# A change to a kernel

A Trainium2 kernel in raw Bass. Each change is traced through the code before it is run; then its result is given, and at the end why.

## The inputs

From the reference program:

~~~python
kernel_name = 'mk_vit_tower_d2_tok_img512_r4_e273f9'
~~~

The reference program's inputs, by name, type and shape:

~~~text
x: float32 [128, 2, 104, 104]
L0_tok_gamma: float32 [10, 104, 104]
L0_tok_beta: float32 [10, 104, 104]
L0_tok_W: float32 [128, 10, 8, 8]
L0_tok_b: float32 [128]
L0_attn_positions: float32 [256, 128]
L0_attn_scales: float32 [256]
L0_attn_values: float32 [256, 128]
L0_attn_W_out: float32 [128, 128]
L0_attn_b_out: float32 [128]
L0_ffn_weight: float32 [128, 128]
L1_ffn_router_w: float32 [64, 128]
L1_ffn_bias: float32 [64]
L1_ffn_shared_w_gate: float32 [2, 64, 128]
L1_ffn_shared_w_up: float32 [2, 64, 128]
L1_ffn_shared_w_down: float32 [2, 128, 64]
L1_ffn_w_gate: float32 [64, 64, 128]
L1_ffn_w_up: float32 [64, 64, 128]
L1_ffn_w_down: float32 [64, 128, 64]
~~~

## The kernel

This version passes the check below. Parts that the changes do not touch are left out, as marked.

~~~python
from contextlib import ExitStack
import concourse.bass as bass
from concourse import mybir
ALU = mybir.AluOpType
ACT = mybir.ActivationFunctionType
AX = mybir.AxisListType
F32 = mybir.dt.float32
BF16 = mybir.dt.bfloat16
I32 = mybir.dt.int32
U32 = mybir.dt.uint32
RMAX = bass.bass_isa.ReduceOp.max
B, CH, S, PATCH, HP = 128, 2, 104, 8, 4
NI = S // PATCH
T = NI * NI
D = 128
NCTX = 5
K = CH * PATCH * PATCH
N = B * T
TG = 4
GA = -(-T // TG)
NN = 256
LN_EPS, TOK_EPS = 1e-5, 1e-7
FP8_MAX = 448.0
NPIX = float(2 * NCTX * S * S)
NPAD = NPIX - 2.0 * (S * S + 4 * (S - HP) ** 2)
ROUND = 1.5 * 2.0 ** 20
MINEXP = 2.0 ** -6
TINY = 1e-30
SCALE = 1.0 / 512.0 ** 0.5
NE, F, TOPK = 64, 64, 6
CAP = int(N * TOPK * 2.0 / NE)
CR = -(-CAP // 128) * 128 + 128
ZR = NE * CR
XI = D
XG = XI + 8
XD = XG + TOPK
XW = XD + TOPK
NY = T * TOPK
OUTSIDE = float(2 ** 20)
BIG = 1e30
HALF = (128, T - 128)
GSTEPS = ((0, 32), (32, GA))
EARLY = TG * GSTEPS[0][1]
M0 = (TOPK * EARLY - NE + 1) // TG * TG
NT = -(-(TOPK * T + NE - 1) // TG) * TG
Q0, NQ = M0 // TG, NT // TG
QS = -(-(TOPK * EARLY + NE) // TG)
SUMS = QS + 10
KEPT = 7
def after(eng, sem, value):
    if not isinstance(value, int) or value > 0:
        eng.wait_ge(sem, value)
def stretch(eng, begin, end, lo, hi, period, do):
    a, b = max(begin, lo), min(end, hi)
    a, b = a + -a % period, b - b % period
    if b - a < 2 * period:
        a = b = end
    for s in range(begin, a):
        do(s // period, s % period)
    if b > a:
        with eng.Fori(a // period, b // period) as i:
            for u in range(period):
                do(i, u)
    for s in range(b, end):
        do(s // period, s % period)
def do_parts(parts, first, stop, slots, period, i, u):
    for lag, fn in parts:
        g = period * i + (u - lag)
        if not isinstance(g, int) or first <= g < stop:
            fn(g, (u - lag) % slots, (period // slots) * i + (u - lag) // slots)
def pipeline(eng, first, stop, parts, slots=2, begin=None, end=None):
    longest = max(lag for lag, _ in parts)
    begin = first if begin is None else begin
# ... lines 74 to 85 left out
            if not isinstance(s, int) or start <= s < start + EVERY * sums_stop:
                do_parts(sums, 0, GSTEPS[0][1], 2, period // EVERY, i, c)
        do_parts(parts, 0, stop, slots, period, i, u)
    stretch(eng, begin, end, start + EVERY * (max(lag for lag, _ in sums) + 2),
            min(stop - 1, start + EVERY * min(sums_stop, GSTEPS[0][1])), period, do)
def place_of(r, late):
    return late + 3 * (r // 2) + 2 * (r % 2)
def braid(eng, begin, end, late, parts, r_first, r_stop):
    nb, period = B // 2, 6
    def do(i, u):
        third, m = (u - late) % 3, (u - late) // 3
        c = 2 * m + (third == 2)
        for kind, lag, fn in parts:
            if kind == 'b':
                g = period * i + (u - lag)
                if not isinstance(g, int) or 0 <= g < nb:
                    fn(g, (u - lag) % 2, 3 * i + (u - lag) // 2)
            elif third != 1:
                g = 4 * i + (c - lag)
                if not isinstance(g, int) or r_first <= g < r_stop:
                    fn(g, (c - lag) % 4, i + (c - lag) // 4)
    longest = max([lag for kind, lag, fn in parts if kind == 'r'])
    stretch(eng, begin, end, place_of(max(r_first + longest, 4 + longest), late), min(nb, place_of(r_stop, late)),
            period, do)
def halves(fn):
    return lambda g, slot, rnd: fn(g, slot % 2, 2 * rnd + slot // 2)
def tiles_of(g, total=T):
    return min(TG, total - TG * g) if isinstance(g, int) else TG
def build(nc, io):
    def dram(name, shape):
        return nc.dram_tensor(name, shape, F32, kind="Internal").ap()
# ... lines 117 to 125 stand in the diff
            return c.enter_context(nc.sbuf_tensor(name, shape, dt))
        def sem(name):
            return ctx.enter_context(nc.semaphore(name))
        bank = [ctx.enter_context(nc.psum_tensor(f"bank{i}", [128, 512], F32)) for i in range(4)]
        wide = [ctx.enter_context(nc.psum_tensor(f"wide{i}", [128, 1024], F32)) for i in range(2)]
        ident = sb("ident", [128, 128])
        identb = sb("identb", [128, 128], BF16)
        ones = sb("ones", [128, 128])
        onesb = sb("onesb", [128, 128], BF16)
        before = sb("before", [128, 128])
        beforeb = sb("beforeb", [128, 128], BF16)
        eps_ln = sb("eps_ln", [128, 1])
        tenth = sb("tenth", [128, 1])
        wq = sb("wq", [128, 128], BF16)
        fscale = sb("fscale", [128, 4])
        mur = sb("mur", [128, B, 2, 2])
        front(nc, io, sb, bank, wide, dict(
            ident=ident, identb=identb, ones=ones, onesb=onesb, before=before, beforeb=beforeb,
            eps_ln=eps_ln, tenth=tenth, wq=wq, fscale=fscale, mur=mur), h1d, gbd, ytk)
        back(nc, io, sb, sem, bank, wide, dict(
            ident=ident, identb=identb, ones=ones, onesb=onesb, before=before, beforeb=beforeb,
            wq=wq, fscale=fscale, mur=mur, eps_ln=eps_ln), h1d, h3d, h4d, xed, ytk, out)
def front(nc, io, sb0, bank, wide, c, h1d, gbd, ytk):
    used = []
    def sem(name):
        used.append(nc.alloc_semaphore(name=name))
        return used[-1]
    with ExitStack() as ctx:
        def sb(name, shape, dt=F32):
            return sb0(name, shape, dt, ctx)
        ident, ones, onesb = c["ident"], c["ones"], c["onesb"]
# ... lines 157 to 180 left out
        mstdT = sb("mstdT", [18, 128], BF16)
        eps_tok = sb("eps_tok", [128, 1])
        tiny = sb("tiny", [128, 1])
        gbs = sb("gbs", [128, 2, 2, D])
        gparts = sb("gparts", [128, 2, 6, D], BF16)
        xs = sb("xs", [128, 2, TG, NCTX, 128])
        weff = sb("weff", [128, 2, TG, NCTX, 128])
        gbx = sb("gbx", [18, 2, TG * D], BF16)
        bst = sb("bst", [128, TG, 6])
        mv = sb("mv", [128, 2, TG, 2])
        std = sb("std", [128, 2, TG])
        rs0 = sb("rs0", [128, 2, TG])
        vr = sb("vr", [128, TG])
        xsq = sb("xsq", [128, 2, TG])
        xh = sb("xh", [128, 2, TG, D])
        xT = sb("xT", [128, TG, D])
        big = sb("big", [128, 6 * TG * NN])
        d2, lnr, rr = (big[:, i * TG * NN:(i + 1) * TG * NN].rearrange("p (j n) -> p j n", j=TG) for i in range(3))
        lg = big[:, 3 * TG * NN:5 * TG * NN].rearrange("p (s j n) -> p s j n", s=2, j=TG)
        mn = sb("mn", [128, 2, TG])
        zz = sb("zz", [128, 2, TG])
        rz = sb("rz", [128, TG])
        eT = big[:, 5 * TG * NN:6 * TG * NN].rearrange("p (j d) -> p j d", d=128)
        bst1 = sb("bst1", [128, TG, 6])
        mvs = sb("mvs", [128, TG, 2])
        mv1 = sb("mv1", [128, T, 2])
        hmax = sb("hmax", [128, T])
        hmin = sb("hmin", [128, T])
        hstd = sb("hstd", [128, T])
        am = sb("am", [128, 8])
        am2 = sb("am2", [128, 2])
# ... lines 212 to 218 stand in the diff
        s_w = sem("s_w")
        s_first = sem("s_first")
        s_gpart = sem("s_gpart")
        s_pq = sem("s_pq")
        s_const = sem("s_const")
        s_fix = sem("s_fix")
        s_vc = sem("s_vc")
        s_sq = sem("s_sq")
        s_sh = sem("s_sh")
        s_var = sem("s_var")
        s_mstd = sem("s_mstd")
        s_mT = sem("s_mT")
        s_gb = sem("s_gb")
        s_gbs = sem("s_gbs")
        s_gbo = sem("s_gbo")
        s_psq = sem("s_psq")
        s_psp = sem("s_psp")
        s_ps3 = sem("s_ps3")
        s_v2 = sem("s_v2")
        def begin_sp(sp):
            w = CH * S * S // 4
            def image(i):
                sp.dma_start(H[:, i * w:(i + 1) * w], io["ximg"][:, i * w:(i + 1) * w]).then_inc(s_img[i], 16)
            image(0)
            for dst, src in ((w5, "w5"), (gam, "gam"), (bet, "bet")):
                sp.dma_start(dst[:, :, :], io[src]).then_inc(s_first, 16)
            sp.dma_start(tokb[:, :], io["tokb"]).then_inc(s_first, 16)
            for i in range(1, 4):
                image(i)
            for dst, src in ((post, "post"), (valt, "valt"), (wot, "wot"), (bout, "bout"), (wffn, "wffn")):
                sp.dma_start(dst[:, :], io[src]).then_inc(s_w, 16)
# ... lines 250 to 261 left out
        def constants(g):
# ... lines 263 to 274 left out
            g.affine_select(out=ident[:, :], in_=ident[:, :], compare_op=ALU.not_equal, fill=1.0, base=0,
                            pattern=[[-1, 128]], channel_multiplier=1).then_inc(s_fix, 1)
            g.affine_select(out=c["before"][:, :], in_=c["before"][:, :], compare_op=ALU.is_ge, fill=1.0,
                            base=0, pattern=[[-1, 128]], channel_multiplier=1).then_inc(s_fix, 1)
# ... lines 279 to 301 left out
        def weigh(v, link, base, dst):
            link(v.tensor_reduce(part[:, 30:31], part[:, base:base + 4], AX.X, ALU.add))
            link(v.tensor_reduce(part[:, 31:32], part[:, base + 4:base + 8], AX.X, ALU.add))
            link(v.tensor_reduce(part[:, 32:33], part[:, base + 8:base + 12], AX.X, ALU.add))
# ... lines 306 to 309 left out
            def link(ins):
                count[0] += 1
                ins.then_inc(s_vc, 1)
                v.wait_ge(s_vc, count[0])
# ... lines 314 to 444 left out
        with nc.Block() as block:
            @block.sync
            def _(sp):
                begin_sp(sp)
                def load_x(g, slot, rnd):
                    nj = tiles_of(g)
                    after(sp, conv_done, g - 1)
                    sp.dma_start(xs[:, slot, 0:nj, :, :], io["xcol"][:, bass.ds(TG * g, nj), :, :])\
                        .then_inc(xs_in[slot], 16)
                def load_gb(g, slot, rnd):
                    nj = tiles_of(g)
                    sp.dma_start(gbx[:, slot, 0:nj * D], gbd[:, bass.ds(TG * D * g, nj * D)])\
                        .then_inc(gb_in[slot], 16)
                def clear(g, slot, rnd):
                    nj = tiles_of(g)
                    sp.dma_start(ytz[:, bass.ds(TG * TOPK * D * g, nj * TOPK * D)].rearrange("p (j n) -> p j n", n=384),
                                 zeros[:, :].unsqueeze(1).to_broadcast([128, 2 * nj, 384])).then_inc(yt_zero, 16)
                def store(g, slot, rnd):
                    nj = tiles_of(g)
                    sp.wait_ge(h1_ready, g + 1)
                    sp.dma_start(h1d[:, bass.ds(TG * g, nj), :], tok[:, bass.ds(TG * g, nj), :])\
# ... lines 466 to 478 left out
            def _(p):
                constants(p)
                p.wait_ge(s_first, 64)
                def fold(g, slot, rnd):
                    nj = tiles_of(g)
                    after(p, conv_done, g - 1)
                    for j in range(nj):
                        for k0, k1 in ((0, 3), (3, NCTX)):
                            ins = p.tensor_tensor(
                                weff[:, slot, j, k0:k1, :], w5[:, k0:k1, :],
                                gam[:, bass.ds(TG * g + j, 1), k0:k1].rearrange("p o c -> p (o c)").unsqueeze(2)
# ... lines 490 to 572 left out
            def _(a):
                def copy_h0(g, slot, rnd):
                    a.wait_ge(conv_done, g + 1)
                    nj = tiles_of(g)
                    a.activation(tok[:, bass.ds(TG * g, nj), :], psY[slot][:, 0:nj * D].rearrange("p (j d) -> p j d", d=D),
# ... lines 578 to 634 left out
            def _(v):
# ... lines 636 to 644 left out
                def stats0(g, slot, rnd):
                    v.wait_ge(h0_ready, g + 1)
                    stats(lambda j: tok[:, bass.ds(TG * g + j, 1), :].rearrange("p o d -> p (o d)"), bst,
                          lambda j: mv[:, slot, j, :], tiles_of(g), bn0, mv0, g)
                def normalise0(g, slot, rnd):
# ... lines 650 to 652 left out
                    for j in range(nj):
                        last = v.tensor_scalar(xh[:, slot, j, :], tok[:, bass.ds(TG * g + j, 1), :].rearrange("p o d -> p (o d)"),
                                               mv[:, slot, j, 0:1], rs0[:, slot, j:j + 1], ALU.subtract, ALU.mult)
                    last.then_inc(xh_ready, 1)
                    v.scalar_tensor_tensor(vr[:, 0:nj], mv[:, slot, 0:nj, 1], float(D), rs0[:, slot, 0:nj],
# ... lines 658 to 674 left out
                def residual(g, slot, rnd):
# ... lines 676 to 680 left out
                    for j in range(nj):
                        t = tok[:, bass.ds(TG * g + j, 1), :].rearrange("p o d -> p (o d)")
                        last = v.scalar_tensor_tensor(t, psO[:, j * D:(j + 1) * D], rz[:, j:j + 1], t, ALU.mult, ALU.add)
                    last.then_inc(h1_ready, 1)
                def stats1(g, slot, rnd):
                    nj = tiles_of(g)
                    v.wait_ge(h1_ready, g + 1)
                    here = tok[:, bass.ds(TG * g, nj), :]
                    v.tensor_reduce(hmax[:, bass.ds(TG * g, nj)], here, AX.X, ALU.max)
                    v.tensor_reduce(hmin[:, bass.ds(TG * g, nj)], here, AX.X, ALU.min)
                    stats(lambda j: tok[:, bass.ds(TG * g + j, 1), :].rearrange("p o d -> p (o d)"), bst1,
                          lambda j: mvs[:, j, :], nj, bn1, mvs_ready, g)
                    v.wait_ge(mvs_ready, g + 1)
                    v.tensor_reduce(mv1[:, bass.ds(TG * g, nj), :], mvs[:, 0:nj, :].unsqueeze(3), AX.X, ALU.max)\
# ... lines 695 to 700 left out
                def link(ins):
                    count[0] += 1
                    ins.then_inc(s_vf, 1)
                    v.wait_ge(s_vf, count[0])
# ... lines 705 to 737 left out
def quantise(v, link, src, scale, tmp, mag, dst):
    link(v.tensor_scalar(tmp, src, scale, FP8_MAX, ALU.mult, ALU.min))
    link(v.tensor_scalar(mag.bitcast(I32), tmp.bitcast(I32), 0x7F800000, None, ALU.bitwise_and))
# ... lines 741 to 743 left out
def back(nc, io, sb0, sem, bank, wide, c, h1d, h3d, h4d, xed, ytk, out):
    ident, identb, ones, onesb = c["ident"], c["identb"], c["ones"], c["onesb"]
    before, beforeb, wq, fscale, mur = c["before"], c["beforeb"], c["wq"], c["fscale"], c["mur"]
    NB = B // 2
    GR = GA
    ES = 4
    EI = 8
    C1 = GSTEPS[0][1]
    early = ExitStack()
    def sb(name, shape, dt=F32):
        return sb0(name, shape, dt)
    def sb_early(name, shape, dt=F32):
        return sb0(name, shape, dt, early)
    def entries(engine, table, first, count, top):
        return nc.values_load_multi_w_load_instructions(
            table[0:1, bass.ds(first, count)], engines=[engine], min_val=0, max_val=top,
            skip_runtime_bounds_check_because="the chip computes the table and keeps it within the bounds")[1]
    wgu = sb("wgu", [128, NE, 2 * F])
    wdt = sb("wdt", [F, NE, D])
    rwt = sb("rwt", [128, NE])
    rbias = sb("rbias", [128, NE])
    sgu = sb("sgu", [128, 4 * F])
    sdt = sb("sdt", [128, D])
    zrow = sb("zrow", [128, XW])
    h3s = sb("h3s", [128, 4, TG, D])
    xr = sb("xr", [128, 4, TG, XW])
    xri = xr[:, :, :, :].bitcast(U32)
    mask = sb("mask", [128, TG, NE], BF16)
    taken = sb("taken", [128, NE])
    taken1 = sb("taken1", [128, NE])
    first1 = sb("first1", [128, NE])
    h4 = sb("h4", [128, 2, TG, D])
    eiota = sb("eiota", [NE + 1, 2], I32)
    iiota = sb("iiota", [NE + 1, M0], I32)
    it = sb("it", [NE + 1, M0])
    itin = sb("itin", [NE + 1, M0])
    oh = sb("oh", [NE + 1, M0])
    col = sb("col", [NE + 1, 32])
    coli = sb("coli", [NE, 2], I32)
    firsti = sb("firsti", [128, NE], I32)
    tin = sb("tin", [1, NT], I32)
    texp = sb("texp", [1, NT], I32)
    ttail = sb("ttail", [1, NE], I32)
    texpb = sb("texpb", [128, NT])
    jki = sb("jki", [128, TG * TOPK], I32)
# ... lines 789 to 794 stand in the diff
    mrs = sb_early("mrs", [128, 2, 8])
    sdb = sb_early("sdb", [128, 4])
    rb = sb_early("rb", [128, 4])
    xq = sb_early("xq", [128, 4, D])
    qmag = sb_early("qmag", [128, 4, D])
    xqb = sb_early("xqb", [128, 4, D], BF16)
    xqT = sb_early("xqT", [128, 4, D], BF16)
    h2 = sb_early("h2", [128, 2, 4, D])
    bstc = sb_early("bstc", [128, 4, 6])
    mvc = sb_early("mvc", [128, 4, 2])
    xn = sb_early("xn", [128, 2, 4, D])
    zsum = sb_early("zsum", [128, 2, 4])
    xnT = sb_early("xnT", [128, 2, T + 1])
    e0 = sb_early("e0", [128, 2, T + 1])
    e1 = sb_early("e1", [128, 2, T + 1])
    rzb = sb_early("rzb", [128, 4])
    h3 = sb_early("h3", [128, 2, 4, D])
    bstd = sb_early("bstd", [128, TG, 6])
    mvd = sb_early("mvd", [128, TG, 2])
    rc = sb_early("rc", [128, TG])
    sdc = sb_early("sdc", [128, TG])
    x4T = sb_early("x4T", [128, TG, D])
    lo = sb_early("lo", [128, TG, NE + 2])
    lr = sb_early("lr", [128, TG, NE + 2])
    t8 = sb_early("t8", [128, TG, 8])
    top1 = sb_early("top1", [128, 2, TG])
    slotm = sb_early("slotm", [128, TG, NE])
    valid = sb_early("valid", [128, TG, NE])
    dest = sb_early("dest", [128, TG, NE])
    dk = sb_early("dk", [128, TG, 8])
    zk = sb_early("zk", [128, TG, TOPK])
    ex = sb_early("ex", [128, TG, NE])
    zz = sb_early("zz4", [128, TG])
    d6 = sb_early("d6", [128, TG, TOPK])
    e6 = sb_early("e6", [128, TG, TOPK])
# ... lines 830 to 836 left out
    xin = sb("xin", [128, ES, TG, XW])
    xini = xin[:, :, :, :].bitcast(U32)
    xeT = sb("xeT", [128, 2, TG, 128])
    the = sb("the", [128, 2, TG, F])
# ... lines 841 to 843 left out
    yo = sb("yo", [128, ES, TG, D])
    match = sb("match", [128, TG, TOPK])
    found = sb("found", [128, TG, 2, TOPK])
    gi = sb("gi", [128, EI, TG, 2])
    idxy = sb("idxy", [128, EI, TG], I32)
    yg = sb("yg", [128, 2, TG, TOPK, D])
# ... lines 850 to 852 left out
    for name in ("s_wt", "s_ws", "s_zr", "s_c", "upto_r", "s_c2", "s_h1",
# ... lines 854 to 860 left out
                 "xet_done", "xeT_r", "geu_done", "the_r", "ae_r", "hh_r", "ht_done", "hT_r", "dn_done", "match_r", "found_r", "gi_r", "idxy_r", "yo_r",
# ... lines 862 to 866 left out
    h4_out = [sem(f"h4_out{i}") for i in range(2)]
    scat = [sem(f"scat{i}") for i in range(4)]
    xin_in = [sem(f"xin_in{i}") for i in range(ES)]
    yo_out = [sem(f"yo_out{i}") for i in range(ES)]
    yg_in = [sem(f"yg_in{i}") for i in range(2)]
    h4_in = [sem(f"h4_in{i}") for i in range(2)]
    ot_out = [sem(f"ot_out{i}") for i in range(2)]
    pQT = bank[0][:, 0:256].bitcast(BF16)
    pF = bank[1]
    pX = (bank[0][:, 256:256 + T], bank[2][:, 2 * T:3 * T])
    pS0, pS1 = bank[2], bank[3]
    pP, rA = wide[0][:, 0:512], wide[0][:, 512:1024]
    rB, rC = wide[1][:, 0:512], wide[1][:, 512:1024]
    LATE = 5
    FILLED = 3
    WHOLE = (0, place_of(GA, LATE) + 1, LATE)
    CUT = place_of(GSTEPS[0][1], LATE) + 1
    eT_ = (bank[0], bank[2])
    eG = (bank[1], bank[3])
    eH = (wide[0][:, 0:512], wide[0][:, 512:1024])
    eO = (wide[1][:, 0:512], wide[1][:, 512:1024])
    SP, PE = mybir.EngineType.SP, mybir.EngineType.PE
    with nc.Block() as block:
        @block.gpsimd
        def _(p):
            p.memset(h1s[:, :, :, :], 0.0).then_inc(n["s_h1"], 1)
            p.memset(zrow[:, :], 0.0).then_inc(n["s_c"], 1)
            p.tensor_tensor(uptob[:, :], beforeb[:, :], identb[:, :], ALU.add).then_inc(n["upto_r"], 1)
            p.iota(jki[:, :], [[1, TG * TOPK]], base=-int(OUTSIDE), channel_multiplier=0)
            p.memset(lo[:, :, :], BIG)
            p.memset(taken[:, :], 0.0)
# ... lines 898 to 903 stand in the diff
                nj = tiles_of(g)
                p.wait_ge(n["row_r"], g + 1)
                p.wait_ge(n["goal_r"], g + 1)
                p.wait_ge(n["idx_r"], g + 1)
                p.nop(nofuse=True)
                for j in range(nj):
# ... lines 910 to 916 stand in the diff
                p.nop(nofuse=True)
# ... lines 918 to 924 stand in the diff
        @block.sync
        def _(sp):
            def load_h1(g, slot, rnd):
                after(sp, n["h2_r"], g - 1)
                src = h1d[bass.ds(2 * g, 2), :, :].rearrange("b t d -> t b d")
                sp.dma_start(h1s[:, slot, 0:4:2, :], src[0:HALF[0]]).then_inc(h1_in[slot], 16)
                sp.dma_start(h1s[0:HALF[1], slot, 1:4:2, :], src[HALF[0]:T]).then_inc(h1_in[slot], 16)
            def store_h3(g, slot, rnd):
                sp.wait_ge(n["h3_r"], g + 1)
                dst = h3d[bass.ds(2 * T * g, 2 * T), :].rearrange("(b t) d -> t b d", t=T)
                sp.dma_start(dst[0:HALF[0]], h3[:, slot, 0:4:2, :]).then_inc(h3_out[slot], 16)
                sp.dma_start(dst[HALF[0]:T], h3[0:HALF[1], slot, 1:4:2, :]).then_inc(h3_out[slot], 16)
            sp.wait_ge(n["s_h1"], 1)
            def load_h3(g, slot, rnd):
                nj = tiles_of(g)
                last = 3 * (slot // 2) + 2 + slot % 2
                for p in range(2):
                    stored = 3 * rnd + (last - p) // 2 + 1
                    sp.wait_ge(h3_out[p], 32 * (min(stored, NB // 2) if isinstance(stored, int) else stored))
                after(sp, n["h4_r"], g - 3)
                sp.dma_start(h3s[:, slot, 0:nj, :],
                             h3d[bass.ds(TG * 128 * g, nj * 128), :].rearrange("(p j) d -> p j d", p=128))\
                    .then_inc(h3_in[slot], 16)
            def store_h4(g, slot, rnd):
                nj = tiles_of(g)
                sp.wait_ge(n["h4_r"], g + 1)
                sp.dma_start(h4d[bass.ds(TG * 128 * g, nj * 128), :].rearrange("(p j) d -> p j d", p=128),
                             h4[:, slot, 0:nj, :]).then_inc(h4_out[slot], 16)
            def load_weights(g, slot, rnd):
                sp.dma_start(wgu[:, bass.ds(g, 1), :], io["wgu"][:, bass.ds(g, 1), :]).then_inc(n["s_wt"], 16)
                sp.dma_start(wdt[:, bass.ds(g, 1), :], io["wdt"][:, bass.ds(g, 1), :]).then_inc(n["s_wt"], 16)
            load_h1(0, 0, 0)
            load_h1(1, 1, 0)
            for dst, src in ((rwt, io["rwt"]), (sgu, io["sgu"]), (sdt, io["sdt"])):
                sp.dma_start(dst[:, :], src).then_inc(n["s_ws"], 16)
            sp.dma_start(rbias[:, :], io["rbias"].rearrange("o e -> (o e)").partition_broadcast(128)).then_inc(n["s_ws"], 16)
            sp.wait_ge(n["s_c"], 1)
            sp.dma_start(xed[ZR:ZR + 128, :], zrow[:, :]).then_inc(n["s_zr"], 16)
            braid(sp, 2, place_of(GR + 2, LATE) + 1, LATE,
                  [('b', 0, load_h1), ('b', 2, load_weights), ('b', 3, store_h3), ('r', 3, halves(store_h4)), ('r', 0, load_h3)], 0, GR)
            def load_rows(q, slot, rnd):
                rows = entries(SP, tin, TG * q, TG, ZR)
                after(sp, n["xet_done"], q - ES + 1)
                after(sp, n["found_r"], q - ES + 1)
                for j, row in enumerate(rows):
                    sp.dma_start(xin[:, slot, j, :], xed[bass.ds(row, 128), :]).then_inc(xin_in[slot], 16)
            def load_y(g, slot, rnd, kept=False):
# ... lines 972 to 978 stand in the diff
                sp.dma_start(h4s[:, slot, 0:nj, :],
                             h4d[bass.ds(TG * 128 * g, nj * 128), :].rearrange("(p j) d -> p j d", p=128))\
                    .then_inc(h4_in[slot], 16)
            def store_out(g, slot, rnd):
                nj = tiles_of(g)
                sp.wait_ge(n["ot_r"], g + 1)
                sp.dma_start(out[bass.ds(TG * 128 * g, nj * 128), :].rearrange("(p j) d -> p j d", p=128),
                             ot[:, slot, 0:nj, :]).then_inc(ot_out[slot], 16)
            def scattered_up_to(groups):
                for k in range(4):
                    sp.wait_ge(scat[k], 16 * TOPK * sum(tiles_of(g) for g in range(k, groups, 4)))
            def spread_up_to(stop):
                for k in range(ES):
                    sp.wait_ge(yo_out[k], 16 * TG * len(range(k, stop, ES)))
            sp.wait_ge(n["tab_ready"], 2)
            sp.wait_ge(n["s_zr"], 16)
            scattered_up_to(C1)
            rows = [(0, load_rows)]
            pipeline(sp, 0, NQ, rows, ES, end=2 * ES)
            def zero_tail(q, slot, rnd):
                row, = entries(SP, ttail, q - 2 * ES, 1, ZR - 128)
                sp.dma_start(xed[bass.ds(row, 128), :], zrow[:, :]).then_inc(n["tail_z"], 16)
            pipeline(sp, 0, NQ, rows + [(0, zero_tail)], ES, begin=2 * ES, end=2 * ES + NE)
            pipeline(sp, 0, NQ, rows, ES, begin=2 * ES + NE, end=Q0)
            sp.wait_ge(n["tail_z"], 16 * NE)
            scattered_up_to(GR)
            pipeline(sp, 0, NQ, rows, ES, begin=Q0, end=SUMS)
            spread_up_to(QS)
            sp.wait_ge(h4_out[0], 16 * (-(-GR // 2)))
            sp.wait_ge(h4_out[1], 16 * (GR // 2))
            move_sums = [(0, load_y), (2, store_out)]
            weave(sp, SUMS, NQ, NQ, rows, ES, SUMS, move_sums, NS)
# ... lines 1011 to 1022 left out
        def _(pe):
# ... lines 1024 to 1061 left out
            def turn_r(g, slot, rnd):
                pe.wait_ge(n["x4_r"], g + 1)
                after(pe, n["h4_r"], g)
                for j in range(tiles_of(g)):
                    last = pe.transpose(rA[:, j * 128:(j + 1) * 128], xr[:, slot, j, 0:D], ident[:, :])
# ... lines 1067 to 1109 left out
            def up(q, slot, rnd):
# ... lines 1111 to 1114 left out
                for j, e in enumerate(experts):
                    last = pe.matmul(eG[slot % 2][:, j * 128:(j + 1) * 128], xeT[:, slot % 2, j, :],
                                     wgu[:, bass.ds(e, 1), :].rearrange("p o f -> p (o f)"), start=True, stop=True)
# ... lines 1118 to 1125 left out
            def down(q, slot, rnd):
# ... lines 1127 to 1130 left out
                for j, e in enumerate(experts):
                    last = pe.matmul(eO[slot % 2][:, j * D:(j + 1) * D], hT[:, slot % 2, j, :],
                                     wdt[:, bass.ds(e, 1), :].rearrange("p o f -> p (o f)"), start=True, stop=True)
# ... lines 1134 to 1169 left out
            pipeline(pe, 0, NQ, [(0, turn_e), (1, up), (3, down), (2, turn_hh)], ES)
        @block.scalar
        def _(a):
# ... lines 1173 to 1192 left out
            def norm_q(g, slot, rnd):
                a.wait_ge(h1_in[slot], 32 * (rnd + 1))
                a.activation(mrs[:, slot, :], mur[:, bass.ds(2 * g, 2), :, :].rearrange("p i h m -> p (i h m)"), ACT.Copy)\
# ... lines 1196 to 1243 left out
            def copy_y(q, slot, rnd):
                a.wait_ge(n["dn_done"], q + 1)
                a.wait_ge(n["gi_r"], q + 1)
                if not isinstance(q, int) or q >= ES:
                    a.wait_ge(yo_out[slot % ES], 16 * TG * (2 * rnd + slot // ES))
                for j in range(TG):
                    last = a.activation(yo[:, slot % ES, j, :], eO[slot % 2][:, j * D:(j + 1) * D], ACT.Copy,
                                        scale=gi[:, slot, j, 0:1])
# ... lines 1252 to 1256 left out
        def _(v):
# ... lines 1258 to 1271 left out
            def quant(g, slot, rnd):
# ... lines 1273 to 1275 left out
                v.tensor_scalar(qmag[:, :, :].bitcast(I32), xq[:, :, :].bitcast(I32), 0x7F800000, None,
# ... lines 1277 to 1321 left out
            def norm(g, slot, rnd):
                nj = tiles_of(g)
                scattered(g, slot, rnd)
                for j in range(nj):
                    last = v.tensor_scalar(xr[:, slot, j, 0:D], h3s[:, slot, j, :], mvd[:, j, 0:1], rc[:, j:j + 1],
                                           ALU.subtract, ALU.mult)
                last.then_inc(n["x4_r"], 1)
            def scattered(g, slot, rnd):
                if not isinstance(g, int) or g >= 4:
                    v.wait_ge(scat[slot], 16 * TOPK * TG * rnd)
            def choose(g, slot, rnd):
# ... lines 1333 to 1349 left out
                v.tensor_tensor(d6[:, 0:nj, :], t8[:, 0:nj, 2:8],
                                top1[:, slot % 2, 0:nj].unsqueeze(2).to_broadcast([128, nj, TOPK]), ALU.add).then_inc(n["d6_r"], 1)
                v.wait_ge(n["rep_r"], g + 1)
                v.tensor_scalar(mask[:, 0:nj, :], lr[:, 0:nj, 0:NE], -BIG / 2, None, ALU.is_le).then_inc(n["mask_r"], 1)
            def silu_gate(g, slot, rnd):
                nj = tiles_of(g)
                v.wait_ge(n["th_r"], g + 1)
                after(v, n["hs_r"], g)
                v.scalar_tensor_tensor(sa[:, 0:nj, :], th[:, 0:nj, :], 1.0,
                                       rC[:, 0:nj * 128].rearrange("p (j f) -> p j f", j=nj), ALU.add, ALU.mult)\
                    .then_inc(n["sa_r"], 1)
            def silu_up(g, slot, rnd):
                nj = tiles_of(g)
                v.wait_ge(n["up_done"], g + 1)
                after(v, n["sh_done"], g)
                v.tensor_tensor(hs[:, 0:nj, :], sa[:, 0:nj, :], rC[:, 0:nj * 128].rearrange("p (j f) -> p j f", j=nj),
                                ALU.mult).then_inc(n["hs_r"], 1)
            def place(g, slot, rnd):
                nj = tiles_of(g)
                v.wait_ge(n["cum_done"], g + 1)
                after(v, n["taken_r"], g)
                v.tensor_tensor(slotm[:, 0:nj, :], rB[:, 256:256 + nj * NE].rearrange("p (j e) -> p j e", j=nj),
                                taken[:, :].unsqueeze(1).to_broadcast([128, nj, NE]), ALU.add).then_inc(n["slot_r"], 1)
                v.wait_ge(n["slot_r"], g + 1)
                v.tensor_tensor(taken[:, :], taken[:, :], rB[:, 0:NE], ALU.add).then_inc(n["taken_r"], 1)
                v.scalar_tensor_tensor(valid[:, 0:nj, :], slotm[:, 0:nj, :], float(CAP), mask[:, 0:nj, :],
                                       ALU.is_lt, ALU.mult).then_inc(n["valid_r"], 1)
                v.tensor_tensor(dest[:, 0:nj, :], slotm[:, 0:nj, :],
                                first1[:, :].unsqueeze(1).to_broadcast([128, nj, NE]), ALU.add).then_inc(n["dest0_r"], 1)
                v.wait_ge(n["dest0_r"], g + 1)
                v.wait_ge(n["valid_r"], g + 1)
                v.tensor_tensor(dest[:, 0:nj, :], dest[:, 0:nj, :], valid[:, 0:nj, :], ALU.mult).then_inc(n["dest_r"], 1)
                v.wait_ge(n["dest_r"], g + 1)
                v.nop(nofuse=True)
                for j in range(nj):
# ... lines 1385 to 1391 stand in the diff
                                       ALU.add, ALU.add).then_inc(n["idx_r"], 1)
            def denominator(g, slot, rnd):
                nj = tiles_of(g)
                v.wait_ge(n["ex_r"], g + 1)
                v.nop(nofuse=True)
                for j in range(nj):
                    last = v.max_index(xri[:, slot, j, XI:XI + 8], t8[:, j, :], lo[:, j, :])
                last.then_inc(n["which_r"], 1)
                v.wait_ge(n["e6_r"], g + 1)
                v.tensor_reduce(s6[:, 0:nj], e6[:, 0:nj, :], AX.X, ALU.add).then_inc(n["s6_r"], 1)
                v.wait_ge(n["s6_r"], g + 1)
                v.scalar_tensor_tensor(den[:, 0:nj], zz[:, 0:nj], 1e-9, s6[:, 0:nj], ALU.mult, ALU.add)\
                    .then_inc(n["den_r"], 1)
                v.wait_ge(n["den_r"], g + 1)
                v.reciprocal(rden[:, 0:nj], den[:, 0:nj]).then_inc(n["rden_r"], 1)
                v.tensor_scalar(xr[:, slot, 0:nj, XD:XW], jk[:, 0:nj, :], token[:, 0:1], None, ALU.add).then_inc(n["goal_r"], 1)
                v.wait_ge(n["goal_r"], g + 1)
                v.tensor_scalar(token[:, :], token[:, :], float(TG * TOPK), None, ALU.add).then_inc(n["token_r"], 1)
                v.wait_ge(n["rden_r"], g + 1)
                v.scalar_tensor_tensor(xr[:, slot, 0:nj, XG:XD], e6[:, 0:nj, :], 0.5,
                                       rden[:, 0:nj].unsqueeze(2).to_broadcast([128, nj, TOPK]), ALU.mult, ALU.mult)\
                    .then_inc(n["row_r"], 1)
            def shared_out(g, slot, rnd):
                nj = tiles_of(g)
                half, pairs = slot % 2, 2 * rnd + slot // 2
                v.wait_ge(n["sh_done"], g + 1)
                if not isinstance(g, int) or g >= 2:
                    v.wait_ge(h4_out[half], 16 * pairs)
                v.scalar_tensor_tensor(h4[:, half, 0:nj, :], rA[:, 0:nj * D].rearrange("p (j d) -> p j d", j=nj), 0.25,
                                       h3s[:, slot, 0:nj, :], ALU.mult, ALU.add).then_inc(n["h4_r"], 1)
            def link_to(name):
                count = [0]
                def link(ins):
                    count[0] += 1
                    ins.then_inc(n[name], 1)
                    v.wait_ge(n[name], count[0])
                return link
            link = link_to("s_c2")
            C = NE
            def constants():
                v.wait_ge(n["s_c"], 2)
                link(v.tensor_copy(col[:, 12:13], eiota[:, 0:1]))
                link(v.tensor_scalar(col[0:C, 5:6], col[0:C, 12:13], float(CR), None, ALU.mult))
                link(v.memset(col[C:C + 1, 12:13], 0.0))
                link(v.memset(col[C:C + 1, 2:3], 128.0 * 16384))
                link(v.memset(col[C:C + 1, 18:19], 128.0 * 16384))
# ... lines 1438 to 1443 stand in the diff
                link(v.tensor_scalar(itin[:, 0:width], it[:, 0:width], start, None, ALU.is_ge))
                link(v.scalar_tensor_tensor(oh[:, 0:width], it[:, 0:width], end, itin[:, 0:width], ALU.is_lt, ALU.mult))
                if pad:
                    link(v.memset(it[C:C + 1, 0:width], 0.0))
                link(v.scalar_tensor_tensor(itin[:, 0:width], it[:, 0:width], base, oh[:, 0:width], ALU.add, ALU.mult))
                return v.tensor_scalar(oh[:, 0:width], oh[:, 0:width], col[:, 12:13], None, ALU.mult)
            def counted(ready, done):
                v.wait_ge(n["taken_r"], GR)
                v.wait_ge(n["h4_r"], GR)
                v.nop(nofuse=True).then_inc(n[ready], 1)
                v.wait_ge(n[done], 1)
                link(v.tensor_scalar(col[0:C, 7:8], rB[0:C, 0:1], float(CAP), None, ALU.min))
            def tables_early():
                link(v.tensor_copy(it[:, :], iiota[:, :]))
                counted("early_v", "early_p")
                link(v.tensor_scalar(coli[:, 0:1], col[0:C, 7:8], 0.0, None, ALU.add))
                link(v.tensor_scalar(coli[:, 1:2], coli[:, 0:1], 7, None, ALU.logical_shift_right))
                link(v.tensor_copy(col[0:C, 1:2], coli[:, 1:2]))
                v.tensor_scalar(col[0:C, 2:3], col[0:C, 1:2], 128.0, None, ALU.mult).then_inc(n["early_v"], 1)
                v.wait_ge(n["early_v"], 2)
                v.wait_ge(n["early_p"], 2)
                link(v.tensor_copy(col[:, 14:15], rB[0:C + 1, 128:129]))
                link(v.tensor_tensor(col[:, 3:4], col[:, 14:15], col[:, 2:3], ALU.add))
                link(v.tensor_tensor(col[0:C, 8:9], col[0:C, 5:6], col[0:C, 14:15], ALU.subtract))
                rows_of(M0, col[:, 14:15], col[:, 3:4], col[:, 8:9], True).then_inc(n["early_v"], 1)
                for step, dst in ((3, texp), (4, tin)):
                    v.wait_ge(n["early_p"], step)
                    for i, w in enumerate(range(0, M0, 512)):
                        m = min(512, M0 - w)
                        if dst is texp:
                            link(v.tensor_copy(texpb[:, w:w + m], (rA, rC)[i][:, 0:m]))
# ... lines 1475 to 1498 left out
                link(v.tensor_tensor(col[:, 28:31], col[:, 20:23], col[:, 16:19], ALU.add))
                link(v.tensor_tensor(col[0:C, 2:3], col[0:C, 5:6], col[0:C, 20:21], ALU.subtract))
                link(v.tensor_tensor(col[0:C, 6:7], col[0:C, 5:6], col[0:C, 16:17], ALU.add))
                link(v.tensor_tensor(col[0:C, 3:4], col[0:C, 6:7], col[0:C, 21:22], ALU.subtract))
                link(v.tensor_tensor(col[0:C, 6:7], col[0:C, 6:7], col[0:C, 17:18], ALU.add))
                link(v.tensor_tensor(col[0:C, 4:5], col[0:C, 6:7], col[0:C, 22:23], ALU.subtract))
                for part in range(3):
                    if part:
                        v.wait_ge(n["late_p"], 2 + part)
                    rows_of(m, col[:, 20 + part:21 + part], col[:, 28 + part:29 + part], col[:, 2 + part:3 + part],
                            part == 2).then_inc(n["late_v"], 1)
                    v.wait_ge(n["late_v"], 3 + part)
                v.wait_ge(n["late_p"], 5)
                link(v.tensor_copy(texp[:, M0:NT], rA[0:1, 0:m]))
                link(v.tensor_copy(texpb[:, M0:NT], rA[:, 0:m]))
                link(v.tensor_copy(tin[:, M0:NT], rC[0:1, 0:m]))
                link(v.tensor_copy(ttail[:, :], rB[0:1, 192:192 + NE]))
                v.nop(nofuse=True).then_inc(n["tab_ready"], 1)
            def pick(q, slot, rnd):
                v.wait_ge(xin_in[slot % ES], 64 * (2 * rnd + slot // ES + 1))
                after(v, n["found_r"], q)
                v.tensor_tensor(match[:, :, :], xini[:, slot % ES, :, XI + 2:XG],
                                texpb[:, bass.ds(TG * q, TG)].unsqueeze(2).to_broadcast([128, TG, TOPK]), ALU.is_equal)\
                    .then_inc(n["match_r"], 1)
                v.wait_ge(n["match_r"], q + 1)
                after(v, n["gi_r"], q)
                v.tensor_tensor(found[:, :, :, :], xin[:, slot % ES, :, XG:XW].rearrange("p j (a k) -> p j a k", a=2),
                                match[:, :, :].unsqueeze(2).to_broadcast([128, TG, 2, TOPK]), ALU.mult).then_inc(n["found_r"], 1)
                v.wait_ge(n["found_r"], q + 1)
                after(v, n["yo_r"], q - EI + 1)
                v.tensor_reduce(gi[:, slot, :, :], found[:, :, :, :], AX.X, ALU.add).then_inc(n["gi_r"], 1)
# ... lines 1530 to 1536 stand in the diff
                v.wait_ge(n["the_r"], q + 1)
                after(v, n["hh_r"], q)
                v.scalar_tensor_tensor(ae[:, :, :], the[:, half, :, :], 1.0, gu[:, :, 0:F], ALU.add, ALU.mult)\
                    .then_inc(n["ae_r"], 1)
                v.wait_ge(n["ae_r"], q + 1)
                after(v, n["ht_done"], q - 1)
                v.tensor_tensor(hh[:, half, :, :], ae[:, :, :], gu[:, :, F:2 * F], ALU.mult).then_inc(n["hh_r"], 1)
            def copy_hT(q, slot, rnd):
                v.wait_ge(n["ht_done"], q + 1)
                after(v, n["dn_done"], q - 1)
                v.tensor_copy(hT[:, slot % 2, :, :].rearrange("p j d -> p (j d)"), eH[slot % 2][0:F, :])\
                    .then_inc(n["hT_r"], 1)
            order = [('b', 1, ffn_out), ('r', 1, halves(silu_gate)), ('b', 0, quant), ('r', 0, stats_r), ('b', 1, root_x),
                     ('r', 0, root_r), ('b', 1, norm_x), ('b', 2, attn_out), ('r', 1, choose), ('r', 1, halves(silu_up)),
                     ('r', 1, place), ('r', 1, denominator), ('r', 0, norm), ('r', 1, shared_out)]
            braid(v, 0, FILLED, LATE, order, 0, GR)
            constants()
            braid(v, FILLED, CUT, LATE, order, 0, GR)
            v.wait_ge(n["taken_r"], C1)
            link(v.tensor_copy(taken1[:, :], taken[:, :]))
            braid(v, CUT, WHOLE[1], LATE, order, 0, GR)
            tables_early()
            tables_late()
            def add_up(g, slot, rnd):
                nj = tiles_of(g)
                y = yg[:, slot, 0:nj, :, :]
                kept = isinstance(g, int) and C1 <= g < C1 + KEPT
                own = h4k[:, g - C1, 0:nj, :] if kept else h4s[:, slot, 0:nj, :]
                v.wait_ge(yg_in[slot], 16 * (rnd + 1))
                for j in range(nj):
                    last = v.tensor_tensor(y[:, j, 0:3, :], y[:, j, 0:3, :], y[:, j, 3:6, :], ALU.add)
# ... lines 1568 to 1637 left out
~~~

## The check

Each version is built for the chip and then run in the instruction-level simulator with its race detector on. The run must end, and the outputs must be finite and agree with the reference within bounds. A version can fail by a data race, a semaphore race, a deadlock, NaN or inf, wrong values, a read of memory that it has not written, or a refusal by the build. The simulator fills memory that was never written with NaN and refuses most reads of bytes that still belong to an earlier tile.

## Change 1, to the kernel above

~~~diff
--- before.py
+++ after.py
@@ -117,9 +117,9 @@
     h1d = dram("h1d", (B, T, D))
     h3d = dram("h3d", (N, D))
     h4d = dram("h4d", (N, D))
-    ytk = dram("ytk", (128 * NY, D))
+    ytk = dram("ytk", (128 * NY + 128, D))
     gbd = nc.dram_tensor("gbd", (18, T * D), BF16, kind="Internal").ap()
-    xed = dram("xed", (ZR + 128, XW))
+    xed = dram("xed", (ZR + 256, XW))
     out = io["out"].rearrange("b t d -> (b t) d")
     with ExitStack() as ctx:
         def sb(name, shape, dt=F32, c=ctx):
@@ -212,7 +212,7 @@
         qtmp = sb("qtmp", [128, D])
         qm = sb("qm", [128, D])
         zeros = sb("zeros", [128, 384])
-        ytz = ytk[:, :].rearrange("(p n) d -> p (n d)", p=128)
+        ytz = ytk[0:128 * NY, :].rearrange("(p n) d -> p (n d)", p=128)
         s_img = [sem(f"s_img{i}") for i in range(4)]
         s_zero = sem("s_zero")
         yt_zero = sem("yt_zero")
@@ -789,6 +789,8 @@
     jk = sb("jk", [128, TG, TOPK])
     token = sb("token", [128, 1])
     tokeni = sb("tokeni", [128, 1], I32)
+    spilli = sb("spilli", [128, 2], I32)
+    spill = sb("spill", [128, 2])
     idxs = sb("idxs", [128, 4, TG, TOPK], I32)
     uptob = sb("uptob", [128, 128], BF16)
     h1s = sb_early("h1s", [128, 2, 4, D])
@@ -898,6 +900,8 @@
             p.memset(col[:, :], 0.0)
             p.iota(eiota[:, :], [[0, 2]], base=0, channel_multiplier=1)
             p.iota(tokeni[:, :], [[0, 1]], base=0, channel_multiplier=NY)
+            p.iota(spilli[:, 0:1], [[0, 1]], base=ZR + 129, channel_multiplier=1)
+            p.iota(spilli[:, 1:2], [[0, 1]], base=128 * NY, channel_multiplier=1)
             p.iota(firsti[:, :], [[CR, NE]], base=1, channel_multiplier=0)
             p.iota(iiota[:, :], [[128, M0]], base=0, channel_multiplier=0).then_inc(n["s_c"], 1)
             def scatter(g, slot, rnd):
@@ -910,7 +914,7 @@
                     for k in range(TOPK):
                         p.indirect_dma_start(
                             xed[:, :], bass.IndirectOffsetOnAxis(ap=idxs[:, slot, j, k:k + 1], axis=0),
-                            xr[:, slot, j, :], None, bounds_check=ZR - 1, oob_is_err=False).then_inc(scat[slot], 16)
+                            xr[:, slot, j, :], None).then_inc(scat[slot], 16)
             def spread(q, slot, rnd):
                 p.wait_ge(n["idxy_r"], q + 1)
                 p.wait_ge(n["yo_r"], q + 1)
@@ -918,7 +922,7 @@
                 for j in range(TG):
                     p.indirect_dma_start(
                         ytk[:, :], bass.IndirectOffsetOnAxis(ap=idxy[:, slot, j:j + 1], axis=0),
-                        yo[:, slot % ES, j, :], None, bounds_check=128 * NY - 1, oob_is_err=False)\
+                        yo[:, slot % ES, j, :], None)\
                         .then_inc(yo_out[slot % ES], 16)
             pipeline(p, 0, GR, [(0, scatter)], 4)
             pipeline(p, 0, NQ, [(0, spread)], EI)
@@ -972,7 +976,7 @@
                 nj = tiles_of(g)
                 after(sp, n["ot_r"], g - 1)
                 sp.dma_start(yg[:, slot, 0:nj, :, :],
-                             ytk[:, :].rearrange("(p t k) d -> p t k d", p=128, k=TOPK)[:, bass.ds(TG * g, nj), :, :])\
+                             ytk[0:128 * NY, :].rearrange("(p t k) d -> p t k d", p=128, k=TOPK)[:, bass.ds(TG * g, nj), :, :])\
                     .then_inc(yg_in[slot], 16)
                 if kept:
                     return
@@ -1385,7 +1389,7 @@
                     last = v.max(dk[:, j, :], dest[:, j, :])
                 last.then_inc(n["dk_r"], 1)
                 v.wait_ge(n["dk_r"], g + 1)
-                v.tensor_scalar(zk[:, 0:nj, :], dk[:, 0:nj, 0:TOPK], 0.0, float(ZR + 1), ALU.is_equal, ALU.mult)\
+                v.tensor_scalar(zk[:, 0:nj, :], dk[:, 0:nj, 0:TOPK], 0.0, spill[:, 0:1], ALU.is_equal, ALU.mult)\
                     .then_inc(n["zk_r"], 1)
                 v.wait_ge(n["zk_r"], g + 1)
                 v.scalar_tensor_tensor(idxs[:, slot, 0:nj, :], dk[:, 0:nj, 0:TOPK], -1.0, zk[:, 0:nj, :],
@@ -1438,6 +1442,7 @@
                 link(v.memset(col[C:C + 1, 8:9], float(ZR)))
                 link(v.memset(col[C:C + 1, 4:5], float(ZR)))
                 link(v.tensor_copy(token[:, :], tokeni[:, :]))
+                link(v.tensor_copy(spill[:, :], spilli[:, :]))
                 link(v.tensor_copy(jk[:, :, :].rearrange("p j k -> p (j k)"), jki[:, :]))
                 link(v.tensor_copy(first1[:, :], firsti[:, :]))
             def rows_of(width, start, end, base, pad):
@@ -1530,7 +1535,7 @@
                 v.wait_ge(n["gi_r"], q + 1)
                 if not isinstance(q, int) or q >= EI:
                     v.wait_ge(yo_out[slot % ES], 16 * TG * (2 * rnd + slot // ES - 1))
-                v.tensor_scalar(idxy[:, slot, :], gi[:, slot, :, 1], OUTSIDE, None, ALU.add).then_inc(n["idxy_r"], 1)
+                v.tensor_scalar(idxy[:, slot, :], gi[:, slot, :, 1], OUTSIDE, spill[:, 1:2], ALU.add, ALU.min).then_inc(n["idxy_r"], 1)
             def act_e(q, slot, rnd):
                 half = slot % 2
                 gu = eG[half][:, :].rearrange("p (j f) -> p j f", j=TG)
~~~

### Trace

1. The diff, hunk by hunk.
 - DRAM `ytk` grows from 128·NY to 128·NY+128 rows, and `xed` from ZR+128 to ZR+256.
 - `ytz` is now cut from `ytk[0:128 * NY, :]`.
 - SBUF gains `spilli` [128,2] I32 and `spill` [128,2] F32.
 - Two Pool iotas fill `spilli`.
 - `scatter` loses `bounds_check=ZR - 1, oob_is_err=False`.
 - `spread` loses `bounds_check=128 * NY - 1, oob_is_err=False`.
 - The `load_y` source is cut to 128·NY rows.
 - `zk` is scaled by `spill[:, 0:1]` in place of ZR+1.
 - `constants()` on Vector copies `spilli` to `spill`.
 - `idxy` gains `spill[:, 1:2], ALU.min`.
 No semaphore or PSUM bank is added.

2. The numbers. S//PATCH = 13, so T = 169 and N = 21632. CAP = int(21632·12/64) = 4056. CR = 32·128+128 = 4224 and ZR = 64·4224 = 270336. NY = 1014 and 128·NY = 129792. NT = ceil((1014+63)/4)·4 = 1080, so NQ = 270. M0 = 705//4·4 = 704.

3. Are the views still right? `ytk[0:128 * NY, :]` divides into p=128, t=169, k=6, the same addresses as before. `clear` also covers rows 0..129791 only. Rows 129792..129919 are never cleared, and `load_y` never reads them. Rows ZR+128..ZR+255 of `xed` lie above the highest read: `load_rows` has top ZR and takes 128 rows, ending at ZR+127. No unwritten read arises here.

4. Who writes `spill` before its first read? The two iotas precede the `iiota` iota, which carries `.then_inc(n["s_c"], 1)`. Vector runs `v.wait_ge(n["s_c"], 2)` in `constants()`, and the other `s_c` increment comes from the zrow memset. Could the last iota complete before the `spilli` ones? It covers 65 partitions, but the Trainium skill's GPSIMD page says that completion needs all eight cores and that idle cores also signal; each core takes its instructions in turn. `link(v.tensor_copy(spill...` then waits on `s_c2`. The first `place` is at position place_of(0,5) = 5 plus its lag, and `constants()` runs after `FILLED` = 3. Written in time.

5. Are the operands legal? `tensor_scalar` with one immediate and one fp32 [128,1] pointer is allowed on Vector. All operands start at partition 0 in SBUF. The values 270465+p and 129792+p are below 2^24, so fp32 is exact. The additional SBUF is 16 bytes per partition before padding; the complete total cannot be formed from the printed lines.

6. Are the indices inside the tensors? For `idxs`, a choice beyond capacity has dk = 0, so the index is 0−1+ZR+129+p = ZR+128+p, at most ZR+255 in a tensor of ZR+256 rows. For `idxy`, a matched row gives goal−2^20+2^20 = goal < 129792, and the minimum leaves it alone. An unmatched row has gi = 0, giving min(1048576, 129792+p) = 129792+p ≤ 129919. All indices are in bounds, so dropping the bounds check causes no access outside. Within one DMA the 128 indices differ by partition, so the uniqueness rule inside one DMA is met.

7. Do two different DMAs now name the same row? Before the change an unmatched index was skipped and wrote nothing. Now each one writes row 129792+p, which depends on p alone and not on tile, j or q. Two tiles that each have padding at partition p write the same 512 bytes of DRAM.

8. How often does this occur? The routed rows total 129792 = 1014·128 when nothing is dropped. The sum of ceil(count/128) over 64 experts is then at most 1014+63 = 1077, and drops only lower the routed row count. With NT = 1080, at least three tiles are pure padding. For those, `v.memset(col[C:C + 1, 4:5], float(ZR))` gives base ZR with index 0 in row C, so `load_rows` reads the zero rows ZR..ZR+127. All of `found` is 0, gi = 0, and all 128 partitions go to spill rows. With typical remainders near half a tile, some 30 such tiles would stand at the end. Some table lines are left out, but the pad entries and the final sizes are printed.

9. Are those DMAs ordered? For the last group q = 269, tiles 1076..1079, `spread` waits once on `idxy_r` and `yo_r`, then runs `for j in range(TG): p.indirect_dma_start(ytk[:, :], ...)` with no wait between the j values. At least j = 1, 2, 3 all write rows 129792..129919. They increment `yo_out[1]` (269 mod 4 = 1), and nothing on Pool waits on it between them.

10. Does group to group order help? `copy_y` waits `yo_out[slot % ES]` at 64·(2·rnd+slot//ES), which means that group q−4 has landed before `yo` is refilled, and `yo_r` carries that to `spread` q. So spreads four groups apart are ordered, but groups q−3..q, up to 16 tiles, are not. Tail tiles of neighbouring experts can also meet in that window. The four DMAs within a group have no order at all.

11. Does the one Pool queue order them? The Trainium skill's DMA page states that two DMAs through the same engine are not ordered as to their writes, that nothing orders DMAs across the 16 engines, and that only a completion semaphore does. Thus these are unordered write-write pairs on the same DRAM bytes. The values are never read, so numbers would stay right; the conflict is only an access race.

12. `scatter` has the same shape: 24 DMAs per group without waits, and any two over-capacity choices at one partition hit row ZR+128+p. An expert would need more than 4056 rows against a mean of 2028, so this depends on the inputs. It is possible, not certain.

13. Could the passing version already hold such a conflict? There each real destination row is distinct: `goal` is unique by token and k, and out-of-range indices wrote nothing. `load_rows` reads early `xed` rows while later scatters run, so a detector that took the whole tensor as the destination would have refused it. A detector that goes by actual rows meets a new overlap.

14. Weighing. Wrong values, NaN, bounds and deadlock have no path found. The fault met is the unordered writes of several `spread` DMAs to rows 129792+p, present for any routing because at least three pad tiles share the last group. The forecast is a data race on `ytk`. The remaining doubt is whether the detector treats two indirect DMAs on one Pool queue as ordered.

Verdict before the run: it fails with a data race (chance of passing: 33 in 100).

### Result

The version failed with a data race.

~~~text
RaceCondition: Single-core race (core 0)
WRITE(xed) without proper synchronization with prior op WRITE(xed) that updates scat0 to 2016, but this WRITE only waited on scat0 >= 1920. Both are SDMA packets (numbered per (queue, engine) ring, over the whole run, in the order their producers registered them): prior is packet #485 on SWDGE queue 0 (qPoolDynamic) engine 5; current is packet #491 on SWDGE queue 0 (qPoolDynamic) engine 5: same ring (engine 5), but no packet from #485 up to (not including) #491 carries DMB or WB, and a bit on the later packet itself orders nothing before it. Remedy: DMB or WB on the earlier packet (or one betw [cut]
Prior Instruction I-2682 :  PL DMACopy out=[dt.float32@xed_set:[[148, 270592], [1, 148]]] in=[dt.float32@xr_set:[[2368, 128], [1, 148]], dt.int32@idxs_set+5:[[96, 128], [1, 1]], R[Pool_last_index_2680]] queue=qPoolDynamic mode=Copy oob_is_err=True cce_op=AluOpType.bypass single_packet=False ant_dge_precooked=False  update:S[scat0]+=16
Current Instruction I-2700 :  PL DMACopy out=[dt.float32@xed_set:[[148, 270592], [1, 148]]] in=[dt.float32@xr_set+148:[[2368, 128], [1, 148]], dt.int32@idxs_set+11:[[96, 128], [1, 1]], R[Pool_last_index_2698]] queue=qPoolDynamic mode=Copy oob_is_err=True cce_op=AluOpType.bypass single_packet=False ant_dge_precooked=False  update:S[scat0]+=16
~~~

## Trying a fix

Step 12's fault: I-2682 and I-2700 are group 20's `scatter` DMAs at (j, k) = (0, 5) and (1, 5). Their common wait, `scat0 >= 1920`, covers groups 0 to 16 only. The text is cut after the remedy. Unordered DMAs need distinct spill rows, step 9's too.

~~~diff
--- before.py
+++ after.py
@@ -118,7 +118,7 @@
     h3d = dram("h3d", (N, D))
     h4d = dram("h4d", (N, D))
-    ytk = dram("ytk", (128 * NY + 128, D))
+    ytk = dram("ytk", (128 * NY + 128 * 4 * TG, D))
     gbd = nc.dram_tensor("gbd", (18, T * D), BF16, kind="Internal").ap()
-    xed = dram("xed", (ZR + 256, XW))
+    xed = dram("xed", (ZR + 128 + 128 * 4 * TG * TOPK, XW))
     out = io["out"].rearrange("b t d -> (b t) d")
     with ExitStack() as ctx:
@@ -790,6 +790,7 @@
     token = sb("token", [128, 1])
     tokeni = sb("tokeni", [128, 1], I32)
-    spilli = sb("spilli", [128, 2], I32)
-    spill = sb("spill", [128, 2])
+    SX = 4 * TG * TOPK
+    spill = sb("spill", [128, SX + ES * TG])
+    spilli = spill[:, :].bitcast(I32)
     idxs = sb("idxs", [128, 4, TG, TOPK], I32)
     uptob = sb("uptob", [128, 128], BF16)
@@ -901,6 +902,6 @@
             p.iota(eiota[:, :], [[0, 2]], base=0, channel_multiplier=1)
             p.iota(tokeni[:, :], [[0, 1]], base=0, channel_multiplier=NY)
-            p.iota(spilli[:, 0:1], [[0, 1]], base=ZR + 129, channel_multiplier=1)
-            p.iota(spilli[:, 1:2], [[0, 1]], base=128 * NY, channel_multiplier=1)
+            p.iota(spilli[:, 0:SX], [[128, SX]], base=ZR + 129, channel_multiplier=1)
+            p.iota(spilli[:, SX:SX + ES * TG], [[128, ES * TG]], base=128 * NY, channel_multiplier=1)
             p.iota(firsti[:, :], [[CR, NE]], base=1, channel_multiplier=0)
             p.iota(iiota[:, :], [[128, M0]], base=0, channel_multiplier=0).then_inc(n["s_c"], 1)
@@ -1390,5 +1391,8 @@
                 last.then_inc(n["dk_r"], 1)
                 v.wait_ge(n["dk_r"], g + 1)
-                v.tensor_scalar(zk[:, 0:nj, :], dk[:, 0:nj, 0:TOPK], 0.0, spill[:, 0:1], ALU.is_equal, ALU.mult)\
+                s0 = TG * TOPK * slot
+                v.scalar_tensor_tensor(zk[:, 0:nj, :], dk[:, 0:nj, 0:TOPK], 0.0,
+                                       spill[:, s0:s0 + nj * TOPK].rearrange("p (j k) -> p j k", k=TOPK),
+                                       ALU.is_equal, ALU.mult)\
                     .then_inc(n["zk_r"], 1)
                 v.wait_ge(n["zk_r"], g + 1)
@@ -1536,5 +1540,7 @@
                 if not isinstance(q, int) or q >= EI:
                     v.wait_ge(yo_out[slot % ES], 16 * TG * (2 * rnd + slot // ES - 1))
-                v.tensor_scalar(idxy[:, slot, :], gi[:, slot, :, 1], OUTSIDE, spill[:, 1:2], ALU.add, ALU.min).then_inc(n["idxy_r"], 1)
+                s0 = SX + TG * (slot % ES)
+                v.scalar_tensor_tensor(idxy[:, slot, :], gi[:, slot, :, 1], OUTSIDE, spill[:, s0:s0 + TG],
+                                       ALU.add, ALU.min).then_inc(n["idxy_r"], 1)
             def act_e(q, slot, rnd):
                 half = slot % 2
~~~

Each scatter in a four-group window gets its own 128 spill rows, as does each spread; reuse comes four groups later, behind `scat` or `yo_out`. The highest indices are ZR+12415 and 128·NY+2047, both inside. New risks are SBUF space, 448 bytes per partition against 16, and the in-place conversion of `spilli` to `spill`. Both look smaller than the fault removed, so a pass is likely. Chance of passing: 82 in 100.

The patched version passed the check.

The run confirms that distinct spill rows remove the race; the patched version was not run on a chip. The patch cures the fault, adds no wait and keeps the bounds checks dropped. It gives up more DRAM rows and SBUF space. The `scatter` half was not tried without the `spread` half, so the latter is not proven to have been needed. In the try, the wait `scat0 >= 1920` counts groups 0, 4, 8, 12 and 16. The message is cut within its remedy, not after it.

## Why change 1 failed

Within one ring a later packet's write is not ordered after an earlier packet's write; the message gives that rule for packets with no DMB or WB from the earlier one up to the later one, and the Trainium skill's DMA page names the completion semaphore as the ordering that a kernel author has. Before the change a dropped choice's index was ZR, past `bounds_check=ZR - 1`, so nothing was written.

On a chip the values would survive: no printed read reaches row ZR+128, since `load_rows` stops at ZR+127. Only the checker objects.

The trace in hindsight. The forecast of a data race was right. Steps 7, 11 and 12 supply the mechanism; the final ranking missed.

Step 14 is false: "The fault met is the unordered writes of several `spread` DMAs" on `ytk`. The fault met is `scatter` on `xed`, whose pipeline Pool issues before `spread`. No run reached the `ytk` conflict; the patched version removes it with 16 spill rows per partition, reused after four groups behind the `yo_out` wait in `copy_y`.

Step 8's "at least three tiles are pure padding" rests partly on left-out late-table lines, and its "some 30" is a guess.

The result settles two doubts: these inputs do drop choices (step 12), and the checker does not order the writes of DMAs on one Pool ring (step 14).

To carry over. When out-of-range scatter indices that were skipped are redirected to real spill rows, give each DMA that can be in flight its own rows, or wait on the earlier DMA's completion semaphore before a later DMA writes the same row, and find the wait that precedes each row's reuse. Rows that nothing reads can still make a write-write race.
